# A change to a kernel

A Trainium2 kernel in raw Bass. Each change is traced through the code before it is run; then its result is given, and at the end why.

## The inputs

From the reference program:

~~~python
kernel_name = 'mk_metaformer_d1_conv_nhwc128_321da1'
~~~

The reference program's inputs, by name, type and shape:

~~~text
x: float32 [16, 128, 128, 128]
L0_conv_wq: float32 [128, 128]
L0_conv_bq: float32 [128]
L0_conv_wk: float32 [128, 128]
L0_conv_bk: float32 [128]
L0_conv_wv: float32 [128, 128]
L0_conv_bv: float32 [128]
L0_conv_wo: float32 [128, 128]
L0_conv_bo: float32 [128]
L0_conv_gamma: float32 [128]
L0_conv_beta: float32 [128]
L0_ffn_gate_w: float32 [64, 128]
L0_ffn_gate_b: float32 [64]
L0_ffn_weight1: float32 [64, 129, 512]
L0_ffn_weight2: float32 [64, 513, 128]
~~~

## The kernel

This version passes the check below. Parts that the changes do not touch are left out, as marked.

~~~python
from contextlib import ExitStack
import concourse.bass as bass
from concourse import mybir
F32 = mybir.dt.float32
U32 = mybir.dt.uint32
ALU = mybir.AluOpType
ACT = mybir.ActivationFunctionType
AX = mybir.AxisListType.X
P = 128
W = 128
TI = 4
NI = P // TI
IC = 4
NK = NI // IC
TC = TI * IC
CW = TC * W
IW = TI * W
XR = 4
NO = 3
HEADS = 8
E = 64
K = 8
EPS_C, EPS_O, EPS_T = 1e-6, 1e-5, 1e-5
SI = 8
NS = NI // SI
SW = SI * TI // 2 * P
HID = 512
HC = HID // P
L_LOAD, L_BNA, L_STA, L_U, L_TRU, L_UT, L_GRAM = 0, 6, 10, 11, 17, 18, 19
S_MUT, S_G, S_A1, S_ATT, S_WP, S_MT = 49, 51, 52, 53, 55, 56
L_MY, L_BNO, L_N, L_GB = 57, 58, 59, 60
L_BNZ, L_STZ, L_STORE = 67, 71, 66
# ... lines 33 to 44 stand in the diff
    with ExitStack() as ctx:
        def sb(name, shape, dt=F32):
            return ctx.enter_context(nc.sbuf_tensor(name, shape, dt))
        def bank(name):
            return ctx.enter_context(nc.psum_tensor(name, [P, 512], F32))
        def sem(name):
            return ctx.enter_context(nc.semaphore(name))
        U = sb("U", [P, 2, NK, CW])
        xa = sb("xa", [P, XR, CW])
        UT = sb("UT", [P, 2, IW])
        zT = sb("zT", [P, 2, IW])
        Ls = sb("Ls", [P, 2, TI * E])
        LTS = sb("LTS", [P, 2, SW])
        ident = sb("ident", [P, P])
# ... lines 59 to 78 left out
        stO = sb("stO", [P, 2, TI, 3])
# ... lines 80 to 82 left out
        CD = sb("CD", [P, 2, 2 * NS * K + NS])
        CI = sb("CI", [P, 2, NS * K], U32)
        NM = sb("NM", [P, 2, NS])
        ci = sb("ci", [P, 2, NS * K], U32)
        soff = sb("soff", [P, NS * K])
        XV = sb("XV", [P, 2, NS * K]); XT = sb("XT", [P, 2, NS * K]); XS = sb("XS", [P, 2, NS])
        tv = sb("tv", [P, K]); tp = sb("tp", [P, K], U32); tpf = sb("tpf", [P, K]); ng = sb("ng", [P, 1])
        pos = sb("pos", [P, 2 * NS * K])
        hot = sb("hot", [P, K, 2 * NS * K])
        tok8 = sb("tok8", [P, K]); e8 = sb("e8", [P, K]); eL = sb("eL", [P, 2, NS])
        sm = sb("sm", [P, 2 + 2 * NS])
# ... lines 94 to 108 stand in the diff
                return v.rearrange("p (a b) -> p a b", a=dims[0])
# ... lines 110 to 138 stand in the diff
        O = [bank(f"O{i}") for i in range(NO)]
        L, MB = LM[:, 0:TI * E], LM[:, TI * E:512]
        s_const = sem("s_const"); s_iota = sem("s_iota"); s_setup = sem("s_setup"); s_wtp = sem("s_wtp"); s_wtc = sem("s_wtc")
        s_x = [sem(f"s_x{i}") for i in range(XR)]
        s_acc = [sem(f"s_acc{i}") for i in range(2 * NK)]
        s_store = [sem(f"s_store{i}") for i in range(2 * NK)]
        s_setup_dve = sem("s_setup_dve")
        names = ("a_bn a_var a_ln a_rstd a_mu u_ready tru ut_ready gram mut muts g g_copied a1 a1s att att_s "
                 "nmx pexp prs p_ready wp wps mt mt_ready my o_bn o_var o_ln o_r o_rs n_done pool_g gb "
# ... lines 148 to 158 stand in the diff
            return c if it is None else it * 2 + c
        def cnt(b, per, extra):
            c, it = b
            base = c * per + extra
            return base if it is None else it * (2 * per) + base
        def item(b, t, lag, per=1):
            c, it = b
            off, i = divmod(t - lag, NI)
# ... lines 167 to 172 stand in the diff
        def dma_uses(b, extra=0):
            c, it = b
            base = 16 * (c // 2 + 1 + extra)
            return base if it is None else it * 16 + base
        def bodies(eng, body):
            for c in range(LOOP0):
                body((c, None))
            with eng.Fori(0, LOOPS) as it:
                body((LOOP0, it))
                body((LOOP0 + 1, it))
            for c in range(NB, LAST):
# ... lines 184 to 186 left out
        def utile(b, i, j):
            o = (i % IC) * IW + j * W
            return U[:, b[0] % 2, i // IC, o:o + W]
# ... lines 190 to 194 left out
        def _(sp):
# ... lines 196 to 204 left out
            def body(b):
                for t in range(NI):
                    if r := item(b, t, L_LOAD, IC):
                        a, k = r
                        wait(sp, S["u_ready"], cnt(a, NK, k - XR + 1))
                        bv = val(a)
                        sp.dma_start(xa[:, k % XR:k % XR + 1, :],
                                     x_v[:, bass.ds(bv, 1), k * CW:(k + 1) * CW]).then_inc(s_x[k % XR], 16)
                    if r := item(b, t, L_STORE, IC):
                        a, k = r
                        n = a[0] % 2 * NK + k
                        wait(sp, s_acc[n], dma_uses(a))
                        bv = val(a)
# ... lines 218 to 223 stand in the diff
            sp.dma_start(b1s, w1[:, W, :]).then_inc(s_bias, 16)
            sp.dma_start(b2s, w2[:, HID, :]).then_inc(s_bias, 16)
            def weights(e, n, s, first):
                if not first:
                    sp.wait_ge(R_["o"], n - WR + 1)
                sp.dma_start(wring[:, s:s + 1, 0:HID], w1v[0:W, bass.ds(e, 1), :]).then_inc(s_w[s], 16)
                sp.dma_start(wring[:, s, HID:2 * HID].rearrange("p (a c o) -> p a c o", a=1, c=HC),
                             w2v[:, bass.ds(e, 1), :, :]).then_inc(s_w[s], 16)
            for s in range(WR):
                weights(s, s, s, True)
# ... lines 234 to 241 stand in the diff
            gp.memset(ident[:, :], 0.0).then_inc(s_iota, 1)
            gp.memset(mask[:, :], 0.0).then_inc(s_iota, 1)
            gp.memset(pick[:, :, :], 0.0).then_inc(s_iota, 1)
            pool.wait_ge(s_iota, 3)
            gp.affine_select(out=ident[:, :], in_=ident[:, :], compare_op=ALU.not_equal, fill=1.0, base=0,
                             pattern=[[-1, P]], channel_multiplier=1).then_inc(s_iota, 1)
            hd = P // HEADS
            mv = mask[:, :].rearrange("p (h d) -> p h d", d=hd)
            gp.affine_select(out=mv, in_=mv, compare_op=ALU.is_ge, fill=-1e30, base=0,
                             pattern=[[-hd, HEADS], [0, hd]], channel_multiplier=1).then_inc(s_iota, 1)
            for g in range(2):
                pv = pick[:, g, :].rearrange("p (r e) -> p r e", r=2)
                gp.affine_select(out=pv, in_=pv, compare_op=ALU.not_equal, fill=1.0, base=-g * E,
                                 pattern=[[0, 2], [-1, E]], channel_multiplier=1).then_inc(s_iota, 1)
            pool.wait_ge(s_iota, 7)
            gp.affine_select(out=mv, in_=mv, compare_op=ALU.is_ge, fill=-1e30, base=hd - 1,
                             pattern=[[hd, HEADS], [0, hd]], channel_multiplier=-1).then_inc(s_iota, 1)
            for g in range(2):
                pool.wait_ge(s_iota, 8 + g)
                gp.iota(soff[g * E:(g + 1) * E, :].rearrange("p (s k) -> p s k", k=K),
                        pattern=[[2 * SI * TI // 2, NS], [0, K]], base=g, channel_multiplier=0,
                        allow_small_or_imprecise_dtypes=True).then_inc(s_iota, 1)
            pool.wait_ge(s_iota, 10)
            gp.iota(pos[:, :], pattern=[[1, 2 * NS * K]], base=0, channel_multiplier=0,
                    allow_small_or_imprecise_dtypes=True).then_inc(s_iota, 1)
# ... lines 267 to 272 stand in the diff
                        a, k = r
                        pool.wait_ge(S["a_rstd"], cnt(a, NK, k + 1))
                        wait(pool, S["trz"], cnt(a, NI, IC * k + IC - 2 * NI))
                        wait(pool, s_store[a[0] % 2 * NK + k], dma_uses(a, -1))
                        gp.tensor_tensor(chunk(a, k).rearrange("p (h w) -> p h w", w=W),
                                         xa[:, k % XR, :].rearrange("p (h w) -> p h w", w=W),
                                         rA[:, k % 2, :].unsqueeze(2).to_broadcast([P, TC, W]),
                                         ALU.mult).then_inc(S["u_ready"], 1)
                    if r := item(b, t, L_GB):
                        a, i = r
                        if i % 2 == 1:
                            p = i // 2
                            pool.wait_ge(S["n_done"], cnt(a, NI, i + 1))
                            o = p % 2 * 2 * IW
                            v = chunk(a, i // IC)[:, o:o + 2 * IW].rearrange("p (h w) -> p h w", w=W)
                            gp.tensor_tensor(v, v, gam_b, ALU.mult).then_inc(S["pool_g"], 1)
                            pool.wait_ge(S["pool_g"], cnt(a, NI // 2, p + 1))
                            gp.tensor_tensor(v, v, bet_b, ALU.add).then_inc(S["gb"], 1)
                            if p % 2 == 1:
                                k = i // IC
                                pool.wait_ge(S["gb"], cnt(a, NI // 2, p + 1))
                                bv = val(a)
# ... lines 295 to 331 stand in the diff
        def _(act):
            sc = nc.scalar
            sc.preload_act_table_set("natural_log_exp_and_others")
            def body(b):
                for t in range(NI):
                    if r := item(b, t, L_UT):
                        a, i = r
                        act.wait_ge(S["tru"], cnt(a, NI, i + 1))
                        wait(act, S["gram"], cnt(a, NI, i - 1))
                        sc.activation(UT[:, i % 2, :], T0[:, :], ACT.Copy).then_inc(S["ut_ready"], 1)
                    if r := item(b, t, L_ZT):
                        a, i = r
# ... lines 344 to 356 stand in the diff
                        sc.activation(sO[:, i % 2, :], vO[:, i % 2, :], ACT.Ln).then_inc(S["o_ln"], 1)
                        act.wait_ge(S["o_ln"], cnt(a, NI, i + 1))
                        sc.activation(rO[:, i % 2, :], sO[:, i % 2, :], ACT.Exp, scale=-0.5).then_inc(S["o_r"], 1)
                    if r := item(b, t, L_LTE):
                        a, i = r
                        act.wait_ge(S["tr2"], cnt(a, NI, i + 1))
                        s = i // SI
                        if i % SI == 0:
                            wait(act, S["seg_exp"], cnt(a, NS, s - 1))
# ... lines 366 to 371 stand in the diff
                        sc.activation(sA[:, :], vA[:, :], ACT.Ln).then_inc(S["a_ln"], 1)
                        act.wait_ge(S["a_ln"], cnt(a, NK, k + 1))
                        sc.activation(rA[:, k % 2, :], sA[:, :], ACT.Exp, scale=-0.5).then_inc(S["a_rstd"], 1)
                    if r := item(b, t, L_STZ, IC):
                        a, k = r
                        act.wait_ge(S["z_var"], cnt(a, NK, k + 1))
                        sc.activation(sZ[:, :], vZ[:, :], ACT.Ln).then_inc(S["z_ln"], 1)
                        act.wait_ge(S["z_ln"], cnt(a, NK, k + 1))
                        sc.activation(rZ[:, k % 2, :], sZ[:, :], ACT.Exp, scale=-0.5).then_inc(S["z_r"], 1)
                    if r := item(b, t, L_EXP, SI):
                        a, s = r
                        act.wait_ge(S["seg_nm"], cnt(a, NS, s + 1))
                        sc.activation(LTS[:, s % 2, :], LTS[:, s % 2, :], ACT.Exp, bias=NM[:, a[0] % 2, s:s + 1],
                                      accum_out=CD[:, a[0] % 2, 2 * NS * K + s:2 * NS * K + s + 1]).then_inc(S["seg_exp"], 1)
                    if (r := item(b, t, S_ATT, NI)):
                        a, _ = r
                        act.wait_ge(S["nmx"], cnt(a, 1, 1))
                        sc.activation(At[:, :], At[:, :], ACT.Exp, bias=mx[:, 0:1],
                                      accum_out=mx[:, 1:2]).then_inc(S["pexp"], 1)
                    if (r := item(b, t, S_TEXP, NI)):
                        a, _ = r
# ... lines 393 to 421 stand in the diff
            pe.wait_ge(s_iota, 7)
            pe.wait_ge(s_const, NCONST)
            for n, i in enumerate((0, 1, 3)):
                last = te.transpose(T0[:, n * P:(n + 1) * P], nat[:, i, :], ident[:, :])
            last.then_inc(s_wtp, 1)
            pe.wait_ge(s_setup, 1)
            te.transpose(L[:, 0:E], gwn[:, 1, :], ident[0:E, 0:E]).then_inc(s_wtp, 1)
            pe.wait_ge(s_wtc, 2)
            def product(a, i):
                if i == 0:
                    pe.wait_ge(S["mt_ready"], cnt(a, 1, 1))
                wait(pe, S["n_done"], cnt(a, NI, i - NO + 1 if i >= NO else i - 1))
# ... lines 434 to 436 left out
            def body(b):
                for t in range(NI):
                    if (r := item(b, t, L_MY)) and r[1] >= 2:
                        product(*r)
                    if r := item(b, t, L_GRAM):
# ... lines 442 to 445 left out
                        for j in range(TI):
                            v = UT[:, i % 2, j * W:(j + 1) * W]
                            last = te.matmul(G[:, 0:P], v, v, start=(i == 0 and j == 0), stop=False)
# ... lines 449 to 496 left out
                    if r := item(b, t, L_TR2):
# ... lines 498 to 500 left out
                        for j in range(TI // 2):
                            last = te.transpose(LT[:, j * P:(j + 1) * P], Ls[:, i % 2, j * P:(j + 1) * P], ident[:, :])
                        last.then_inc(S["tr2"], 1)
                    if r := item(b, t, L_LOG):
# ... lines 505 to 511 left out
                        for j in range(TI):
                            last = te.matmul(L[:, j * E:(j + 1) * E], zT[:, i % 2, j * W:(j + 1) * W], gwT[:, :],
                                             start=True, stop=True)
                        last.then_inc(S["lg"], 1)
                    if r := item(b, t, L_TRZ):
                        a, i = r
                        if i % IC == 0:
                            pe.wait_ge(s_acc[a[0] % 2 * NK + i // IC], dma_uses(a))
                        wait(pe, S["zt_ready"], cnt(a, NI, i))
                        for j in range(TI):
                            last = te.transpose(T1[:, j * W:(j + 1) * W], utile(a, i, j), ident[:, :])
# ... lines 523 to 575 stand in the diff
            dve.wait_ge(s_const, NCONST)
            chain = [0]
            def link(ins):
# ... lines 579 to 581 left out
            link(ve.tensor_scalar(hbk[:, :], bqk[:, 1, :], float(HW), None, ALU.mult))
            link(ve.tensor_reduce(gws[:, 0:1], gwn[:, 0, :], AX, ALU.add))
            link(ve.tensor_scalar(gws[:, 1:2], gws[:, 0:1], 1.0 / W, None, ALU.mult))
            ve.tensor_scalar(gwn[:, 1, :], gwn[:, 0, :], gws[:, 1:2], None, ALU.subtract).then_inc(s_setup, 1)
            dve.wait_ge(s_wtp, 1)
            ve.tensor_copy(wT[:, :, :], T0[:, 0:3 * P].rearrange("p (n f) -> p n f", n=3)).then_inc(s_wtc, 1)
# ... lines 588 to 590 left out
            def body(b):
                for t in range(NI):
# ... lines 593 to 596 left out
                    if r := item(b, t, L_BNO):
                        a, i = r
                        dve.wait_ge(S["my"], cnt(a, NI, i + 1))
                        for n in range(TI // 2):
                            last = ve.bn_stats(stO[:, i % 2, 2 * n:2 * n + 2, :].rearrange("p n s -> p (n s)"), pair(O[i % NO], n))
# ... lines 602 to 612 left out
                    if (r := item(b, t, S_TOP, NI)):
# ... lines 614 to 631 left out
                        M = 2 * NS * K
# ... lines 633 to 670 left out
                    if r := item(b, t, L_BNA):
                        a, i = r
                        k = i // IC
                        if i % IC == 0:
                            c, it = a
                            base = 16 * (2 * c + k // XR + 1)
                            dve.wait_ge(s_x[k % XR], base if it is None else it * 64 + base)
                            wait(dve, S["a_mu"], cnt(a, NK, k - 1))
                        for n in range(TI // 2):
                            j = i % IC * TI + 2 * n
                            last = ve.bn_stats(stA[:, k % 2, j:j + 2, :].rearrange("p n s -> p (n s)"), pair(xa[:, k % XR, :], j // 2))
                        last.then_inc(S["a_bn"], 1)
                    if r := item(b, t, L_STA, IC):
                        a, k = r
# ... lines 685 to 690 stand in the diff
                        if i % IC == 0:
                            dve.wait_ge(s_acc[a[0] % 2 * NK + k], dma_uses(a))
                        for n in range(TI // 2):
                            j = i % IC * TI + 2 * n
                            last = ve.bn_stats(stZ[:, k % 2, j:j + 2, :].rearrange("p n s -> p (n s)"), pair(chunk(a, k), j // 2))
                        last.then_inc(S["z_bn"], 1)
                    if r := item(b, t, L_STZ, IC):
# ... lines 698 to 707 stand in the diff
                        dve.wait_ge(S["lt_done"], cnt(a, NI, SI * s + SI))
                        if s == 0:
                            wait(dve, S["cross"], cnt(a, 1, -1))
                        dve.sem_inc(S["tick"], 1)
                        ve.max(CD[:, q, s * K:(s + 1) * K], LTS[:, s % 2, :]).then_inc(S["seg_v"], 1)
                    if (r := item(b, t, L_MAXI, SI)):
# ... lines 714 to 716 left out
                        dve.sem_inc(S["tick"], 1)
                        ve.max_index(CI[:, q, s * K:(s + 1) * K], CD[:, q, s * K:(s + 1) * K], LTS[:, s % 2, :]).then_inc(S["seg_i"], 1)
                        ve.tensor_scalar(NM[:, q, s:s + 1], CD[:, q, s * K:s * K + 1], -1.0, None, ALU.mult).then_inc(S["seg_nm"], 1)
# ... lines 720 to 730 left out
                    if (r := item(b, t, S_TOP + 1, NI)):
                        a, _ = r
                        M = 2 * NS * K
                        dve.wait_ge(S["t1"], cnt(a, 4, 4))
                        xt = XT[:, :, :].rearrange("p g n -> p (g n)").unsqueeze(1).to_broadcast([P, K, M])
# ... lines 736 to 738 left out
                    if (r := item(b, t, S_FIN, NI)):
                        a, _ = r
                        dve.wait_ge(S["texp"], cnt(a, 1, 1))
                        ve.tensor_tensor(sm[:, 2:2 + 2 * NS], eL[:, :, :].rearrange("p g n -> p (g n)"),
                                         XS[:, :, :].rearrange("p g n -> p (g n)"), ALU.mult).then_inc(S["t2"], 1)
                        dve.wait_ge(S["t2"], cnt(a, 5, 3))
                        ve.tensor_reduce(sm[:, 0:1], sm[:, 2:2 + 2 * NS], AX, ALU.add).then_inc(S["t2"], 1)
# ... lines 746 to 748 left out
                        bv = val(a)
                        for g in range(2):
                            h = slice(g * E, (g + 1) * E)
# ... lines 752 to 824 stand in the diff
    import numpy as np
    import concourse.bacc as bacc
    from concourse.bass_utils import run_bass_kernel_spmd as run
# ... lines 828 to 838 left out
~~~

## The check

Each version is built for the chip and then run in the instruction-level simulator with its race detector on. The run must end, and the outputs must be finite and agree with the reference within bounds. A version can fail by a data race, a semaphore race, a deadlock, NaN or inf, wrong values, a read of memory that it has not written, or a refusal by the build. The simulator fills memory that was never written with NaN and refuses most reads of bytes that still belong to an earlier tile.

## Change 1, to the kernel above

~~~diff
--- before.py
+++ after.py
@@ -33,12 +33,14 @@
 L_TRZ, L_ZT, L_LOG, L_SC, L_TR2, L_LTE = 70, 71, 72, 73, 73, 74
 L_MAX, L_MAXI, L_EXP = 82, 86, 87
 S_CAND, S_CROSS, S_TOP, S_TEXP, S_FIN = 111, 112, 112, 114, 115
+S_GATH, S_POOL, STEP = 70, 72, 1
 def program(nc, x, wq, bq, wk, bk, wv, wo, gamma, beta, gate_w, gate_b, w1, w2, out):
     NB = x.shape[0]
     HW = x.shape[2] * x.shape[3]
     SCALE = float(HW) ** -0.5
     LOOP0, LOOPS = 4, (NB - 4) // 2
-    LAST = NB + (S_FIN + NI - 1) // NI
+    LAST = NB + 3
+    assert LAST * NI > S_FIN + (NB - 1) * NI and LAST * NI > NB * NI + S_POOL + STEP * (NB - 1)
     x_v = x.rearrange("b c h w -> c b (h w)")
     out_v = out.rearrange("b c h w -> c b (h w)")
     rows_v = out.rearrange("b c h w -> (b c h) w")
@@ -94,15 +96,15 @@
         top8 = sb("top8", [P, K])
         TV = sb("TV", [P, NB * 4])
         TK = sb("TK", [P, NB * 4])
-        TKG = sb("TKG", [P, NB * 4], U32)
-        room = U[:, :, :, :].rearrange("p a k n -> p (a k n)")
-        used = [0]
-        def place(*dims, dt=F32, parts=P):
+        halves = [U[:, h, :, :].rearrange("p k n -> p (k n)") for h in range(2)]
+        used = [0, 0]
+        def place(h, *dims, dt=F32, parts=P):
             n = 1
             for d in dims:
                 n *= d
-            v = room[0:parts, used[0]:used[0] + n]
-            used[0] += n
+            assert used[h] + n <= NK * CW, (h, used)
+            v = halves[h][0:parts, used[h]:used[h] + n]
+            used[h] += n
             if dt is not F32:
                 v = v.bitcast(dt)
             if len(dims) == 2:
@@ -110,29 +112,29 @@
             if len(dims) == 3:
                 return v.rearrange("p (a b c) -> p a b c", a=dims[0], b=dims[1])
             return v
-        Q = place(NB, 4 * P, parts=E)
-        before = place(4, 4 * P)
-        EQ = place(2, 4, 4 * P)
-        D = place(2, 4 * P)
-        R = place(2, 4, W)
-        RC = place(2, 4, W)
-        fold = place(E)
-        FV = place(2, 4, E)
-        FW = place(2, 4, E)
-        allone = place(P)
-        tvb = place(2, 4); tkb = place(2, 4); wvb = place(2, 4); nfirst = place(2, 4)
-        idx = place(2, 4, dt=U32); idxs = place(NB * 4, dt=U32); idxq = place(2, 4, dt=U32)
-        boff = place(NB, 4); tkg_f = place(NB * 4)
-        stR = place(2, 4, 3); vR = place(2, 4); sR = place(2, 4); rR = place(2, 4)
-        junk = place(4 * P)
-        sel = place(E, NB, parts=E)
-        b1s = place(HID, parts=E); b2s = place(W, parts=E)
-        PT = place(E, NB)
-        HT = place(2, HC * NB)
-        OT = place(NB, E)
-        OB = place(2, E); OE = place(2, W, parts=E); QB = place(2, 4 * P, parts=E); C = place(2, 4 * P)
+        EQ = place(0, NB, 4, P)
+        D = place(0, 2, 4, P)
+        first = place(0, 2, 4, P)
+        before = place(0, P)
+        fold = place(0, E)
+        FW = place(0, 2, 4, E)
+        allone = place(0, P)
+        wvb = place(0, 2, 4); nfirst = place(0, 2, 4)
+        idx = place(0, NB, 4, dt=U32)
+        idxs = place(0, NB, 4, dt=U32)
+        rowf = place(0, NB, 4); boff = place(0, NB)
+        stR = place(0, 2, 4, 3); vR = place(0, 2, 4); sR = place(0, 2, 4); rR = place(0, 2, 4)
+        PT = place(0, E, NB)
+        b1s = place(1, HID, parts=E); b2s = place(1, W, parts=E)
+        b1T = place(1, HC, E); b2T = place(1, E)
+        HB = place(1, 2, HC * NB); HT = place(1, 2, HC * NB)
+        OT = place(1, NB, 2, E)
+        V = place(1, 2, 4, W)
+        CS = 4
+        C = place(1, CS, 4, W)
         WR = 8
-        wring = xa[:, :, :].rearrange("p a (b n) -> p (a b) n", n=2 * HID)
+        wring = place(1, WR, 2 * HID)
+        R = xa[:, :, :].rearrange("p a (b j w) -> p (a b) j w", j=4, w=W)
         w1v = w1.rearrange("e d h -> d e h")
         w2v = w2[:, 0:HID, :].rearrange("e (c p) o -> p e c o", p=P)
         T0, T1, G, LM, LT = (bank(n) for n in ("T0", "T1", "G", "LM", "LT"))
@@ -148,11 +150,11 @@
                  "z_bn z_var z_ln z_r trz zt_ready lg l_scaled tr2 lt_done seg_v seg_i seg_nm seg_exp "
                  "tick c1 cand cross crossed t1 t2 texp fin").split()
         S = {n: sem("s_" + n) for n in names}
-        s_tail = sem("s_tail"); s_prep = sem("s_prep"); s_bias = sem("s_bias"); s_tkg = sem("s_tkg")
-        s_rows = [sem("s_rows0"), sem("s_rows1")]; s_sc = [sem("s_sc0"), sem("s_sc1")]
+        s_tail = sem("s_tail"); s_prep = sem("s_prep"); s_bias = sem("s_bias")
+        s_rows = [sem(f"s_rows{i}") for i in range(2)]; s_sc = [sem(f"s_sc{i}") for i in range(CS)]
         s_w = [sem(f"s_w{i}") for i in range(WR)]
-        tnames = ("cols idx diag row eq eqn fv qmm q_done cn cnf idxs rbn rvar rln rr cen wv fw pmm p_done "
-                  "h ht o ot ob obt oe qb cmm c tick_pe tick_pool").split()
+        tnames = ("rowf idx diag row eq fst nf idxs rbn rvar rln rr wv cen fw pmm p_done "
+                  "bt btc h hb ht o ot xt v cmm c").split()
         R_ = {n: sem("r_" + n) for n in tnames}
         def val(b):
             c, it = b
@@ -167,6 +169,10 @@
             if it is None and not 0 <= c + off < NB:
                 return None
             return ((c + off, it), i // per) if i % per == 0 else None
+        def late(b, t, start):
+            c, it = b
+            n, rest = divmod((c - NB) * NI + t - start, STEP)
+            return n if it is None and rest == 0 and 0 <= n < NB else None
         def wait(eng, s, value):
             if not (isinstance(value, int) and value <= 0):
                 eng.wait_ge(s, value)
@@ -218,6 +224,7 @@
                         sp.dma_start(out_v[:, bass.ds(bv, 1), k * CW:(k + 1) * CW],
                                      U[:, a[0] % 2, k:k + 1, :]).then_inc(s_store[n], 16)
             bodies(sp, body)
+            sp.wait_ge(S["trz"], NB * NI)
             for n in range(2 * NK):
                 sp.wait_ge(s_store[n], 16 * (NB // 2))
             sp.sem_inc(s_tail, 1)
@@ -234,8 +241,8 @@
             with sp.Fori(1, E // WR) as g:
                 for s in range(WR):
                     weights(g * WR + s, g * WR + s, s, False)
-            for q in range(2):
-                sp.wait_ge(s_sc[q], 64 * (NB // 2))
+            for q in range(CS):
+                sp.wait_ge(s_sc[q], 64 * (NB // CS))
         @block.gpsimd
         def _(pool):
             gp = nc.gpsimd
@@ -267,6 +274,21 @@
             pool.wait_ge(s_const, NCONST)
             gam_b = gam[:, :].unsqueeze(1).to_broadcast([P, 2 * TI, W])
             bet_b = bet[:, :].unsqueeze(1).to_broadcast([P, 2 * TI, W])
+            def gather(n):
+                if n == 0:
+                    pool.wait_ge(s_tail, 1)
+                    gp.memset(before, 1.0).then_inc(s_prep, 1)
+                    gp.memset(allone, 1.0).then_inc(s_prep, 1)
+                    gp.iota(boff, pattern=[[HW, NB]], base=0, channel_multiplier=0,
+                            allow_small_or_imprecise_dtypes=True).then_inc(s_prep, 1)
+                    pool.wait_ge(s_prep, 3)
+                    gp.affine_select(out=before, in_=before, compare_op=ALU.is_gt, fill=0.0,
+                                     base=0, pattern=[[-1, P]], channel_multiplier=1).then_inc(s_prep, 1)
+                pool.wait_ge(R_["idx"], n + 1)
+                for j in range(4):
+                    gp.indirect_dma_start(out=R[:, n, j, :], out_offset=None, in_=rows_v,
+                                          in_offset=bass.IndirectOffsetOnAxis(ap=idx[:, n, j:j + 1], axis=0),
+                                          ).then_inc(s_rows[n % 2], 16)
             def body(b):
                 for t in range(NI):
                     if r := item(b, t, L_U, IC):
@@ -295,37 +317,20 @@
                                 gp.dma_start(U[:, a[0] % 2, k:k + 1, :],
                                              x_v[:, bass.ds(bv, 1), k * CW:(k + 1) * CW],
                                              accum_op=ALU.add).then_inc(s_acc[a[0] % 2 * NK + k], 16)
+                    if (n := late(b, t, S_GATH)) is not None:
+                        gather(n)
             bodies(pool, body)
-            pool.wait_ge(s_tail, 1)
-            gp.memset(before, 1.0).then_inc(s_prep, 1)
-            gp.memset(sel, 0.0).then_inc(s_prep, 1)
-            gp.memset(allone, 1.0).then_inc(s_prep, 1)
-            pool.wait_ge(s_prep, 3)
-            gp.iota(boff, pattern=[[HW // W * P // P * W, NB], [0, 4]], base=0, channel_multiplier=0,
-                    allow_small_or_imprecise_dtypes=True).then_inc(s_prep, 1)
-            gp.affine_select(out=sel, in_=sel, compare_op=ALU.not_equal, fill=1.0, base=0,
-                             pattern=[[-1, E], [0, NB]], channel_multiplier=1).then_inc(s_prep, 1)
-            for j in range(4):
-                gp.affine_select(out=before[:, j, :], in_=before[:, j, :], compare_op=ALU.is_gt, fill=0.0,
-                                 base=P * j, pattern=[[-1, 4 * P]], channel_multiplier=1).then_inc(s_prep, 1)
-            with pool.Fori(0, NB // 2) as g:
-                for q in range(2):
-                    n = g * 2 + q
-                    pool.wait_ge(R_["idx"], n + 1)
-                    pool.sem_inc(R_["tick_pool"], 1)
-                    for j in range(4):
-                        gp.indirect_dma_start(out=R[:, q, j, :], out_offset=None, in_=rows_v,
-                                              in_offset=bass.IndirectOffsetOnAxis(ap=idx[:, q, j:j + 1], axis=0),
-                                              ).then_inc(s_rows[q], 16)
-            with pool.Fori(0, NB // 2) as g:
-                for q in range(2):
-                    n = g * 2 + q
-                    pool.wait_ge(R_["c"], n + 1)
-                    pool.sem_inc(R_["tick_pool"], 1)
-                    for j in range(4):
+            for g in range(0, NB, CS):
+                for j in range(4):
+                    for n in range(g, g + CS):
+                        q = n % CS
+                        if j == 0:
+                            pool.wait_ge(R_["c"], n + 1)
+                        else:
+                            pool.wait_ge(s_sc[q], (n // CS) * 64 + j * 16)
                         gp.indirect_dma_start(out=rows_v,
-                                              out_offset=bass.IndirectOffsetOnAxis(ap=idxq[:, q, j:j + 1], axis=0),
-                                              in_=C[:, q, j * P:(j + 1) * P], in_offset=None,
+                                              out_offset=bass.IndirectOffsetOnAxis(ap=idxs[:, n, j:j + 1], axis=0),
+                                              in_=C[:, q, j, :], in_offset=None,
                                               bounds_check=NB * P * P - 1, oob_is_err=False,
                                               compute_op=ALU.add).then_inc(s_sc[q], 16)
         @block.scalar
@@ -344,13 +349,6 @@
                         act.wait_ge(S["trz"], cnt(a, NI, i + 1))
                         wait(act, S["lg"], cnt(a, NI, i - 1))
                         sc.activation(zT[:, i % 2, :], T1[:, :], ACT.Copy).then_inc(S["zt_ready"], 1)
-                    if r := item(b, t, L_N):
-                        a, i = r
-                        act.wait_ge(S["o_rs"], cnt(a, NI, i + 1))
-                        for j in range(TI):
-                            last = sc.activation(utile(a, i, j), O[i % NO][:, j * W:(j + 1) * W], ACT.Identity,
-                                                 scale=rO[:, i % 2, j:j + 1], bias=mO[:, i % 2, j:j + 1])
-                        last.then_inc(S["n_done"], 1)
                     if r := item(b, t, L_BNO):
                         a, i = r
                         act.wait_ge(S["o_var"], cnt(a, NI, i + 1))
@@ -366,6 +364,13 @@
                         o = i % SI * TI * E
                         sc.activation(LTS[:, s % 2, o:o + TI * E], LT[:, 0:TI * E], ACT.Identity,
                                       bias=gb2[:, 0:1]).then_inc(S["lt_done"], 1)
+                    if r := item(b, t, L_N):
+                        a, i = r
+                        act.wait_ge(S["o_rs"], cnt(a, NI, i + 1))
+                        for j in range(TI):
+                            last = sc.activation(utile(a, i, j), O[i % NO][:, j * W:(j + 1) * W], ACT.Identity,
+                                                 scale=rO[:, i % 2, j:j + 1], bias=mO[:, i % 2, j:j + 1])
+                        last.then_inc(S["n_done"], 1)
                     if r := item(b, t, L_STA, IC):
                         a, k = r
                         act.wait_ge(S["a_var"], cnt(a, NK, k + 1))
@@ -393,29 +398,24 @@
                         act.wait_ge(S["t1"], cnt(a, 4, 4))
                         sc.activation(e8[:, :], tv[:, :], ACT.Exp, bias=ng[:, 0:1])
                         sc.activation(eL[:, :, :], XV[:, :, 0:NS * K:K], ACT.Exp, bias=ng[:, 0:1]).then_inc(S["texp"], 1)
+                    if (n := late(b, t, S_POOL)) is not None:
+                        act.wait_ge(R_["rvar"], n + 1)
+                        sc.activation(sR[:, n % 2, :], vR[:, n % 2, :], ACT.Ln).then_inc(R_["rln"], 1)
+                        act.wait_ge(R_["rln"], n + 1)
+                        sc.activation(rR[:, n % 2, :], sR[:, n % 2, :], ACT.Exp, scale=-0.5).then_inc(R_["rr"], 1)
+                    if (n := late(b, t, S_POOL + 1)) is not None:
+                        act.wait_ge(R_["pmm"], n + 1)
+                        sc.activation(PT[:, :, n:n + 1], O[n % 2][:, 0:E].unsqueeze(2), ACT.Copy).then_inc(R_["p_done"], 1)
             bodies(act, body)
-            with act.Fori(0, NB // 2) as g:
-                for q in range(2):
-                    n = g * 2 + q
-                    act.wait_ge(R_["rvar"], n + 1)
-                    sc.activation(sR[:, q, :], vR[:, q, :], ACT.Ln).then_inc(R_["rln"], 1)
-                    act.wait_ge(R_["rln"], n + 1)
-                    sc.activation(rR[:, q, :], sR[:, q, :], ACT.Exp, scale=-0.5).then_inc(R_["rr"], 1)
-                    act.wait_ge(R_["qmm"], n + 1)
-                    sc.activation(Q[:, bass.ds(n, 1), :], O[q][0:E, :].unsqueeze(1), ACT.Copy).then_inc(R_["q_done"], 1)
-                    act.wait_ge(R_["pmm"], n + 1)
-                    sc.activation(PT[:, :, bass.ds(n, 1)], (L, LT)[q][:, 0:E].unsqueeze(2), ACT.Copy).then_inc(R_["p_done"], 1)
             with act.Fori(0, E // 2) as g:
                 for q in range(2):
                     n = g * 2 + q
-                    act.wait_ge(R_["h"], n + 1)
-                    sc.activation(HT[:, q, :], (G, O[2])[q][:, 0:HC * NB], ACT.Gelu).then_inc(R_["ht"], 1)
-            with act.Fori(0, NB // 2) as g:
-                for q in range(2):
-                    n = g * 2 + q
-                    act.wait_ge(R_["cmm"], n + 1)
-                    act.wait_ge(R_["qb"], n + 1)
-                    sc.activation(C[:, q, :], O[q][:, :], ACT.Copy).then_inc(R_["c"], 1)
+                    act.wait_ge(R_["hb"], n + 1)
+                    sc.activation(HT[:, q, :], HB[:, q, :], ACT.Gelu).then_inc(R_["ht"], 1)
+            for n in range(NB):
+                act.wait_ge(R_["cmm"], n + 1)
+                wait(act, s_sc[n % CS], n // CS * 64)
+                sc.activation(C[:, n % CS, :, :].rearrange("p j w -> p (j w)"), O[n % 2][:, :], ACT.Copy).then_inc(R_["c"], 1)
         @block.tensor
         def _(pe):
             te = nc.tensor
@@ -523,53 +523,58 @@
                         last.then_inc(S["trz"], 1)
                     if (r := item(b, t, L_MY)) and r[1] < 2:
                         product(*r)
+                    if (n := late(b, t, S_POOL)) is not None:
+                        pe.wait_ge(R_["diag"], n + 1)
+                        te.matmul(O[2][:, :], allone, D[:, n % 2, :, :].rearrange("p j w -> p (j w)"),
+                                  start=True, stop=True).then_inc(R_["row"], 1)
+                    if (n := late(b, t, S_POOL + 1)) is not None:
+                        pe.wait_ge(R_["fw"], n + 1)
+                        wait(pe, R_["p_done"], n - 1)
+                        for j in range(4):
+                            last = te.matmul(O[n % 2][:, 0:E], R[:, n, j, :], FW[:, n % 2, j, :], start=(j == 0), stop=(j == 3))
+                        last.then_inc(R_["pmm"], 1)
             bodies(pe, body)
-            pe.wait_ge(s_prep, 9)
             pe.wait_ge(s_bias, 32)
-            with pe.Fori(0, NB // 2) as g:
-                for q in range(2):
-                    n = g * 2 + q
-                    pe.wait_ge(R_["diag"], n + 1)
-                    te.matmul((T0, T1)[q][:, :], allone, D[:, q, :], start=True, stop=True).then_inc(R_["row"], 1)
-                    pe.wait_ge(R_["fv"], n + 1)
-                    for j in range(4):
-                        last = te.matmul(O[q][0:E, :], FV[:, q, j, :], EQ[:, q, j, :], start=(j == 0), stop=(j == 3))
-                    last.then_inc(R_["qmm"], 1)
-                    pe.wait_ge(R_["fw"], n + 1)
-                    for j in range(4):
-                        last = te.matmul((L, LT)[q][:, 0:E], RC[:, q, j, :], FW[:, q, j, :], start=(j == 0), stop=(j == 3))
-                    last.then_inc(R_["pmm"], 1)
+            for c in range(HC):
+                te.transpose(G[:, c * E:(c + 1) * E], b1s[:, c * P:(c + 1) * P], ident[0:E, 0:E])
+            te.transpose(G[:, HC * E:(HC + 1) * E], b2s, ident[0:E, 0:E]).then_inc(R_["bt"], 1)
+            pe.wait_ge(R_["btc"], 1)
             pe.wait_ge(R_["p_done"], NB)
-            def experts(g):
+            def hidden(n, s, uses):
+                pe.wait_ge(s_w[s], uses)
+                for c in range(HC):
+                    last = te.matmul((G, O[2])[s % 2][:, c * NB:(c + 1) * NB], wring[:, s, c * P:(c + 1) * P],
+                                     PT[:, bass.ds(n, 1), :], start=True, stop=True)
+                last.then_inc(R_["h"], 1)
+            def output(n, s):
+                pe.wait_ge(R_["ht"], n + 1)
+                wait(pe, R_["ot"], n - 1)
+                for c in range(HC):
+                    last = te.matmul((T0, T1)[s % 2][:, 0:NB], wring[:, s, HID + c * P:HID + (c + 1) * P],
+                                     HT[:, s % 2, c * NB:(c + 1) * NB], start=(c == 0), stop=(c == HC - 1))
+                last.then_inc(R_["o"], 1)
+            hidden(0, 0, 32)
+            for s in range(1, WR):
+                hidden(s, s, 32)
+                output(s - 1, s - 1)
+            with pe.Fori(1, E // WR) as g:
                 for s in range(WR):
-                    q = s % 2
-                    n = g * WR + s
-                    pe.wait_ge(s_w[s], g * 32 + 32)
-                    for c in range(HC):
-                        h = (G, O[2])[q][:, c * NB:(c + 1) * NB]
-                        te.matmul(h, wring[:, s, c * P:(c + 1) * P], PT[:, bass.ds(n, 1), :], start=True, stop=False)
-                        last = te.matmul(h, b1s[:, c * P:(c + 1) * P], sel[:, bass.ds(n, 1), :], start=False, stop=True)
-                    last.then_inc(R_["h"], 1)
-                    pe.wait_ge(R_["ht"], n + 1)
-                    wait(pe, R_["ot"], n - 1)
-                    for c in range(HC):
-                        te.matmul((T0, T1)[q][:, 0:NB], wring[:, s, HID + c * P:HID + (c + 1) * P],
-                                  HT[:, q, c * NB:(c + 1) * NB], start=(c == 0), stop=False)
-                    te.matmul((T0, T1)[q][:, 0:NB], b2s, sel[:, bass.ds(n, 1), :], start=False, stop=True).then_inc(R_["o"], 1)
-            experts(0)
-            with pe.Fori(1, E // WR) as g:
-                experts(g)
-            with pe.Fori(0, NB // 2) as g:
-                for q in range(2):
-                    n = g * 2 + q
-                    pe.wait_ge(R_["ob"], n + 1)
-                    pe.sem_inc(R_["tick_pe"], 1)
-                    te.transpose((T0, T1)[q][0:E, 0:P], OB[:, q, :], ident[:, :]).then_inc(R_["obt"], 1)
-                    pe.wait_ge(R_["qb"], n + 1)
-                    for j in range(4):
-                        last = te.matmul(O[q][:, j * P:(j + 1) * P], QB[:, q, j * P:(j + 1) * P], OE[:, q, :],
-                                         start=True, stop=True)
-                    last.then_inc(R_["cmm"], 1)
+                    hidden(g * WR + s, s, g * 32 + 32)
+                    output(g * WR + s - 1, (s - 1) % WR)
+            output(E - 1, WR - 1)
+            pe.wait_ge(R_["ot"], E)
+            def turn(n):
+                te.transpose((T0, T1)[n % 2][:, 0:P], OT[:, n, :, :].rearrange("p g e -> p (g e)"), ident[:, :]).then_inc(R_["xt"], 1)
+            turn(0)
+            for n in range(NB):
+                if n + 1 < NB:
+                    wait(pe, R_["v"], n)
+                    turn(n + 1)
+                pe.wait_ge(R_["v"], n + 1)
+                wait(pe, R_["c"], n - 1)
+                for j in range(4):
+                    last = te.matmul(O[n % 2][:, j * P:(j + 1) * P], EQ[:, n, j, :], V[:, n % 2, j, :], start=True, stop=True)
+                last.then_inc(R_["cmm"], 1)
         @block.vector
         def _(dve):
             ve = nc.vector
@@ -685,6 +690,10 @@
                         dve.wait_ge(S["a_bn"], cnt(a, NI, IC * k + IC))
                         wait(dve, S["u_ready"], cnt(a, NK, k - 1))
                         ve.tensor_scalar(vA[:, :], stA[:, k % 2, :, 2], 1.0 / W, EPS_C, ALU.mult, ALU.add).then_inc(S["a_var"], 1)
+                    if r := item(b, t, L_BNO):
+                        a, i = r
+                        dve.wait_ge(S["o_r"], cnt(a, NI, i + 1))
+                        ve.scalar_tensor_tensor(mO[:, i % 2, :], stO[:, i % 2, :, 1], -1.0, rO[:, i % 2, :], ALU.mult, ALU.mult).then_inc(S["o_rs"], 1)
                     if r := item(b, t, L_BNZ):
                         a, i = r
                         k = i // IC
@@ -698,10 +707,6 @@
                         a, k = r
                         dve.wait_ge(S["z_bn"], cnt(a, NI, IC * k + IC))
                         ve.tensor_scalar(vZ[:, :], stZ[:, k % 2, :, 2], 1.0 / W, EPS_T, ALU.mult, ALU.add).then_inc(S["z_var"], 1)
-                    if r := item(b, t, L_BNO):
-                        a, i = r
-                        dve.wait_ge(S["o_r"], cnt(a, NI, i + 1))
-                        ve.scalar_tensor_tensor(mO[:, i % 2, :], stO[:, i % 2, :, 1], -1.0, rO[:, i % 2, :], ALU.mult, ALU.mult).then_inc(S["o_rs"], 1)
                     if r := item(b, t, L_MAX, SI):
                         a, s = r
                         q = a[0] % 2
@@ -752,73 +757,75 @@
                             ve.tensor_scalar(TV[h, bass.ds(bv * 4, 4)], e8[h, g * 4:g * 4 + 4], sm[h, 1:2], None, ALU.mult)
                             last = ve.tensor_copy(TK[h, bass.ds(bv * 4, 4)], tok8[h, g * 4:g * 4 + 4])
                         last.then_inc(S["fin"], 1)
+                    if (n := late(b, t, S_GATH)) is not None:
+                        if n == 0:
+                            dve.wait_ge(s_prep, 4)
+                            ve.tensor_tensor(fold, ident[:, 0:E], ident[:, E:2 * E], ALU.add)
+                        dve.wait_ge(S["fin"], n + 1)
+                        ve.tensor_scalar(rowf[:, n, :], TK[:, n * 4:n * 4 + 4], boff[:, n:n + 1], None, ALU.add).then_inc(R_["rowf"], 1)
+                        dve.wait_ge(R_["rowf"], n + 1)
+                        ve.tensor_copy(idx[:, n, :], rowf[:, n, :]).then_inc(R_["idx"], 1)
+                    if (n := late(b, t, S_POOL)) is not None:
+                        q = n % 2
+                        ve.tensor_tensor(D[:, q, :, :], ident[:, :].unsqueeze(1).to_broadcast([P, 4, P]),
+                                         TK[:, n * 4:n * 4 + 4].unsqueeze(2).to_broadcast([P, 4, P]), ALU.mult).then_inc(R_["diag"], 1)
+                        dve.wait_ge(s_rows[q], 64 * (n // 2 + 1))
+                        for m in range(2):
+                            last = ve.bn_stats(stR[:, q, 2 * m:2 * m + 2, :].rearrange("p n s -> p (n s)"),
+                                               R[:, n, 2 * m:2 * m + 2, :].rearrange("p h w -> p w h"))
+                        last.then_inc(R_["rbn"], 1)
+                        dve.wait_ge(R_["rbn"], n + 1)
+                        ve.tensor_scalar(vR[:, q, :], stR[:, q, :, 2], 1.0 / W, EPS_T, ALU.mult, ALU.add).then_inc(R_["rvar"], 1)
+                        ve.tensor_tensor(R[:, n, :, :], R[:, n, :, :], stR[:, q, :, 1].unsqueeze(2).to_broadcast([P, 4, W]),
+                                         ALU.subtract).then_inc(R_["cen"], 1)
+                        dve.wait_ge(R_["rr"], n + 1)
+                        ve.tensor_tensor(wvb[:, q, :], TV[:, n * 4:n * 4 + 4], rR[:, q, :], ALU.mult).then_inc(R_["wv"], 1)
+                        dve.wait_ge(R_["wv"], n + 1)
+                        wait(dve, R_["pmm"], n - 1)
+                        ve.tensor_tensor(FW[:, q, :, :], fold.unsqueeze(1).to_broadcast([P, 4, E]),
+                                         wvb[:, q, :].unsqueeze(2).to_broadcast([P, 4, E]), ALU.mult).then_inc(R_["fw"], 1)
+                    if (n := late(b, t, S_POOL + 1)) is not None:
+                        q = n % 2
+                        dve.wait_ge(R_["row"], n + 1)
+                        ve.tensor_tensor(EQ[:, n, :, :], O[2][:, :].rearrange("p (j w) -> p j w", j=4),
+                                         TK[:, n * 4:n * 4 + 4].unsqueeze(2).to_broadcast([P, 4, P]), ALU.is_equal).then_inc(R_["eq"], 1)
+                        dve.wait_ge(R_["eq"], n + 1)
+                        ve.tensor_tensor(first[:, q, :, :], EQ[:, n, :, :], before.unsqueeze(1).to_broadcast([P, 4, P]),
+                                         ALU.mult).then_inc(R_["fst"], 1)
+                        dve.wait_ge(R_["fst"], n + 1)
+                        ve.tensor_reduce(nfirst[:, q, :], first[:, q, :, :], AX, ALU.add).then_inc(R_["nf"], 1)
+                        dve.wait_ge(R_["nf"], 2 * n + 1)
+                        ve.tensor_scalar(nfirst[:, q, :], nfirst[:, q, :], 0.5, float(1 << 20), ALU.is_gt, ALU.mult).then_inc(R_["nf"], 1)
+                        dve.wait_ge(R_["nf"], 2 * n + 2)
+                        ve.tensor_tensor(idxs[:, n, :], nfirst[:, q, :], rowf[:, n, :], ALU.add).then_inc(R_["idxs"], 1)
             bodies(dve, body)
-            dve.wait_ge(s_tail, 1)
-            dve.wait_ge(s_prep, 9)
-            ve.tensor_tensor(fold, ident[:, 0:E], ident[:, E:2 * E], ALU.add).then_inc(s_tkg, 1)
-            dve.wait_ge(S["fin"], NB)
-            ve.tensor_tensor(tkg_f, TK[:, :], boff.rearrange("p a b -> p (a b)"), ALU.add).then_inc(s_tkg, 1)
-            dve.wait_ge(s_tkg, 2)
-            ve.tensor_copy(TKG[:, :], tkg_f).then_inc(s_tkg, 1)
-            dve.wait_ge(s_tkg, 3)
-            with dve.Fori(0, NB // 2) as g:
-                for q in range(2):
-                    n = g * 2 + q
-                    ve.tensor_copy(tvb[:, q, :], TV[:, bass.ds(n * 4, 4)])
-                    ve.tensor_copy(tkb[:, q, :], TK[:, bass.ds(n * 4, 4)]).then_inc(R_["cols"], 1)
-                    ve.tensor_copy(idx[:, q, :], TKG[:, bass.ds(n * 4, 4)]).then_inc(R_["idx"], 1)
-                    dve.wait_ge(R_["cols"], n + 1)
-                    for j in range(4):
-                        last = ve.tensor_scalar(D[:, q, j * P:(j + 1) * P], ident[:, :], tkb[:, q, j:j + 1], None, ALU.mult)
-                    last.then_inc(R_["diag"], 1)
-                    for j in range(4):
-                        ve.tensor_scalar(FV[:, q, j, :], fold, tvb[:, q, j:j + 1], None, ALU.mult)
-                    dve.wait_ge(R_["row"], n + 1)
-                    for j in range(4):
-                        last = ve.tensor_scalar(EQ[:, q, j, :], (T0, T1)[q][:, :], tkb[:, q, j:j + 1], None, ALU.is_equal)
-                    last.then_inc(R_["fv"], 1)
-                    dve.wait_ge(R_["fv"], n + 1)
-                    for j in range(4):
-                        ve.tensor_tensor_reduce(junk, EQ[:, q, j, :], before[:, j, :], 1.0, 0.0, ALU.mult, ALU.add,
-                                                nfirst[:, q, j:j + 1]).then_inc(R_["cn"], 1)
-                        dve.wait_ge(R_["cn"], n * 4 + j + 1)
-                    ve.tensor_scalar(nfirst[:, q, :], nfirst[:, q, :], 0.5, float(1 << 20), ALU.is_gt, ALU.mult).then_inc(R_["cnf"], 1)
-                    dve.wait_ge(R_["cnf"], n + 1)
-                    ve.tensor_tensor(idxs[:, bass.ds(n * 4, 4)], nfirst[:, q, :], tkg_f[:, bass.ds(n * 4, 4)], ALU.add).then_inc(R_["idxs"], 1)
-                    dve.wait_ge(s_rows[q], g * 64 + 64)
-                    for m in range(2):
-                        last = ve.bn_stats(stR[:, q, 2 * m:2 * m + 2, :].rearrange("p n s -> p (n s)"),
-                                           R[:, q, 2 * m:2 * m + 2, :].rearrange("p h w -> p w h"))
-                    last.then_inc(R_["rbn"], 1)
-                    dve.wait_ge(R_["rbn"], n + 1)
-                    ve.tensor_scalar(vR[:, q, :], stR[:, q, :, 2], 1.0 / W, EPS_T, ALU.mult, ALU.add).then_inc(R_["rvar"], 1)
-                    ve.tensor_tensor(RC[:, q, :, :], R[:, q, :, :], stR[:, q, :, 1].unsqueeze(2).to_broadcast([P, 4, W]), ALU.subtract)
-                    dve.wait_ge(R_["rr"], n + 1)
-                    ve.tensor_tensor(wvb[:, q, :], tvb[:, q, :], rR[:, q, :], ALU.mult).then_inc(R_["wv"], 1)
-                    dve.wait_ge(R_["wv"], n + 1)
-                    for j in range(4):
-                        last = ve.tensor_scalar(FW[:, q, j, :], fold, wvb[:, q, j:j + 1], None, ALU.mult)
-                    last.then_inc(R_["fw"], 1)
-            with dve.Fori(0, E // 2) as g:
-                for q in range(2):
-                    n = g * 2 + q
-                    dve.wait_ge(R_["o"], n + 1)
-                    ve.tensor_copy(OT[:, :, bass.ds(n, 1)], (T0, T1)[q][:, 0:NB].unsqueeze(2)).then_inc(R_["ot"], 1)
-            dve.wait_ge(R_["ot"], E)
-            dve.wait_ge(R_["q_done"], NB)
-            dve.wait_ge(R_["idxs"], NB)
-            def spread(g):
-                for q in range(2):
-                    n = g * 2 + q
-                    wait(dve, s_sc[q], g * 64)
-                    ve.tensor_copy(OB[:, q:q + 1, :], OT[:, bass.ds(n, 1), :]).then_inc(R_["ob"], 1)
-                    ve.tensor_copy(idxq[:, q, :], idxs[:, bass.ds(n * 4, 4)])
-                    ve.tensor_copy(QB[:, q:q + 1, :], Q[:, bass.ds(n, 1), :])
-                    dve.wait_ge(R_["obt"], n + 1)
-                    ve.tensor_copy(OE[:, q, :], (T0, T1)[q][0:E, 0:P]).then_inc(R_["qb"], 1)
-            spread(0)
-            with dve.Fori(1, NB // 2) as g:
-                spread(g)
+            dve.wait_ge(R_["bt"], 1)
+            ve.tensor_copy(b1T, G[:, 0:HC * E].rearrange("p (c e) -> p c e", e=E))
+            ve.tensor_copy(b2T, G[:, HC * E:(HC + 1) * E]).then_inc(R_["btc"], 1)
+            dve.wait_ge(R_["btc"], 1)
+            def hidden(n, s):
+                dve.wait_ge(R_["h"], n + 1)
+                ve.tensor_tensor(HB[:, s % 2, :].rearrange("p (c b) -> p c b", b=NB),
+                                 (G, O[2])[s % 2][:, 0:HC * NB].rearrange("p (c b) -> p c b", b=NB),
+                                 b1T[:, :, bass.ds(n, 1)].to_broadcast([P, HC, NB]), ALU.add).then_inc(R_["hb"], 1)
+            def output(n, s):
+                dve.wait_ge(R_["o"], n + 1)
+                ve.tensor_tensor(OT[:, :, :, bass.ds(n, 1)],
+                                 (T0, T1)[s % 2][:, 0:NB].unsqueeze(2).unsqueeze(3).to_broadcast([P, NB, 2, 1]),
+                                 b2T[:, bass.ds(n, 1)].unsqueeze(2).unsqueeze(3).to_broadcast([P, NB, 2, 1]), ALU.add).then_inc(R_["ot"], 1)
+            hidden(0, 0)
+            hidden(1, 1)
+            output(0, 0)
+            with dve.Fori(1, E // 2) as g:
+                for s in range(2):
+                    hidden(g * 2 + s, s)
+                    output(g * 2 + s - 1, 1 - s)
+            output(E - 1, 1)
+            for n in range(NB):
+                dve.wait_ge(R_["xt"], n + 1)
+                wait(dve, R_["cmm"], n - 1)
+                ve.tensor_tensor(V[:, n % 2, :, :], (T0, T1)[n % 2][:, 0:P].unsqueeze(1).to_broadcast([P, 4, W]),
+                                 TV[:, n * 4:n * 4 + 4].unsqueeze(2).to_broadcast([P, 4, W]), ALU.mult).then_inc(R_["v"], 1)
 _INS = ["x", "L0_conv_wq", "L0_conv_bq", "L0_conv_wk", "L0_conv_bk", "L0_conv_wv", "L0_conv_wo", "L0_conv_gamma",
         "L0_conv_beta", "L0_ffn_gate_w", "L0_ffn_gate_b", "L0_ffn_weight1", "L0_ffn_weight2"]
 def kernel(**inputs):
~~~

### Trace

1. Diff, in order.
- Constants: S_GATH=70, S_POOL=72, STEP=1, LAST=NB+3, an assert.
- Buffers: tail buffers go into the two halves of U. `R` becomes a view of `xa` with one slot per sample, and `wring` moves from `xa` into half 1.
- Semaphores: `s_rows` stays two, `s_sc` becomes CS=4, `tnames` is renewed.
- `late` is added. SP gains a wait on `trz`.
- Pool: gathers move into the body and scatters are unrolled.
- ACT: `L_N` moves later, the pooling activations enter the body, and HT, C are redone.
- PE: row matmul into O[2], pooling matmul into O[n%2], bias transposes into G, an expert pipeline, turns in T0/T1.
- DVE: `o_rs` moves before BNZ, the late blocks are added, the expert and V code is new.

2. Space. Each half holds NK*CW = 8*2048 = 16384 floats. `R` takes 8192 floats of `xa`, 512 per sample, so at most 16 samples; take NB=16. Half 0: EQ 8192, D 1024, first 1024, before 128, fold 64, FW 512, allone 128, PT 1024 and a few hundred small ones, about 12.4K. Half 1: 512+128+256+64+128+128+2048+1024+2048+8192 = 14528. Both fit.

3. Schedule. `late` gives n = (c-16)*32 + t - start. In global steps, gather n runs at 582+n and pool n at 584+n. The second pool part runs at 585+n, ending at 600. LAST*NI = 608, so all fit. In the Fori bodies c is 4 or 5 with `it` set, and `late` returns None. `fin` of sample 15 is at step 480+115 = 595, before gather 15 at 597.

4. Is U free when the tail writes it? The last stores are issued at step 574 and the last `trz` is at 581. SP waits `S["trz"]` for 512 and all stores before `s_tail`. DVE also reads U in `L_BNZ`, last at 578. PE's TR2 at step 581 handles i=28, whose input comes from a DVE scaling at step 581, behind that bn_stats in the DVE FIFO. The PE wait for it is in left-out lines, so this link is likely but unseen. For half 0, `o_rs` of sample 15 at step 569 follows the sample 14 read at 546, and the stores depend on it.

5. Can step 582 deadlock? DVE waits `s_prep` 4, Pool gives it after `s_tail`, and SP gives that after PE step 581 and the stores. Those need DVE only up to step 581. No cycle.

6. Gather semaphores. Gather n increments `s_rows[n % 2]` four times by 16. DVE pool n waits `64 * (n // 2 + 1)`. Can gather n+2 already be in flight then? At DVE step 584 the block for gather 2 comes first and increments `idx` to 3; pool 0 then waits `s_rows[0]` for 64. Pool's gather 2 waits only `idx` 3. So gathers 0 and 2 may both feed the semaphore while 64 is awaited. The Trainium skill's DMA page warns of exactly this: two DMAs in flight on one semaphore can meet the earlier one's wait before its data has landed. Nothing printed orders them except their common issuing queue, and completion on it is not ordered. This is a possible fault, dependent on completion order.

7. The row bank, O[2]. PE at pool n:
`pe.wait_ge(R_["diag"], n + 1)`, then a matmul into `O[2][:, :]` incrementing `row`.
DVE reads it in the S_POOL+1 block: `dve.wait_ge(R_["row"], n + 1)`, then `ve.tensor_tensor(EQ[:, n, :, :], O[2]...`.
First trips:
- Step 584: DVE writes D(0), diag=1. PE writes row 0 into O[2], row=1.
- Step 585, DVE: the S_POOL block comes first and writes D(1), diag=2. It then waits for rows, does statistics, waits `rr` and writes FW(1). Only afterwards does the S_POOL+1 block read O[2] for EQ(0).
- Step 585, PE: the S_POOL block with n=1 also comes first. Its one wait is diag>=2, already met, and it overwrites O[2] with row 1.
Does any wait hold PE back until `eq` 1? PE never waits on `eq`. Its preceding instruction is the row 0 matmul of step 584, since the S_POOL+1 block has not yet run with any n. So PE's write of row 1 and DVE's read for EQ(0) are unordered, and the write normally comes first.

8. Middle and last trips. At step 592 PE writes row 8 after diag=9. DVE increments that before its EQ(7) read. The PE wait for `fw` 7 at step 591 precedes EQ(6) on DVE, so it does not protect EQ(7) either. At n=15 the write of row 15 meets EQ(14) in the same way. Only EQ(15) has no successor in the pooling phase. The hazard recurs fifteen times, and the second access shares bank and quadrants as well as bytes.

9. Other late buffers. D(2) overwrites D(0) at step 586, after EQ(0) waited `row` 1. FW(n) waits `pmm` n-1. PE's O[n%2] waits `p_done` n-1. RC is gone; R is centred in place, and PE waits `fw`, which DVE increments after that subtraction. DVE reads TK after `fin`.

10. Experts. PE writes the hidden bank of n+2 after `output(n + 1)`, which waits `ht` n+2, so `hb` of n is done. The T0/T1 bank of n waits `ot` n-1. G's bias transposes are copied before `btc` 1, and PE waits for it. `btc` is one increment on the later of two DVE copies, in FIFO order. Turn n+1 waits `v` n, which frees its T bank. O[n%2] waits `c` n-1. C slots wait `s_sc` for n//4*64, and scatters of one slot are serial. The operands are on engines that may use PSUM.

11. Weighing. The shared `s_rows` count is reached slightly earlier but depends on how completions of one queue interleave. The O[2] overwrite has no ordering edge on any schedule, and program order on both engines pushes the write ahead of the read. The forecast is a data race on PSUM bank O[2] between PE's row matmul for n+1 and DVE's `is_equal` for n, with a semaphore race on `s_rows` as the second candidate.

Verdict before the run: it fails with a data race (chance of passing: 4 in 100).

### Result

The version failed with a semaphore race.

~~~text
SemaphoreRace: DVE (I-16597) waits for semaphore $202 s_rows0 >= 64, which can be met by Pool (I-1528) (incremented it to 16), Pool (I-1531) (incremented it to 32), Pool (I-1534) (incremented it to 48), Pool (I-1537) (incremented it to 64) and also by Pool (I-1554) (incremented it to 80), Pool (I-1557) (incremented it to 96), Pool (I-1560) (incremented it to 112), Pool (I-1563) (incremented it to 128): on hardware the wait may pass after either.
~~~

## Trying a fix

Step 6 found this: `s_rows0 >= 64` on DVE is sample 0's wait; Pool's 16 to 64 are gather 0, its 80 to 128 gather 2. Four semaphores put the next user behind the wait. Step 7's `O[2]` overwrite is mended too, with a wait on `eq`.

~~~diff
--- before.py
+++ after.py
@@ -152,5 +152,5 @@
         S = {n: sem("s_" + n) for n in names}
         s_tail = sem("s_tail"); s_prep = sem("s_prep"); s_bias = sem("s_bias")
-        s_rows = [sem(f"s_rows{i}") for i in range(2)]; s_sc = [sem(f"s_sc{i}") for i in range(CS)]
+        s_rows = [sem(f"s_rows{i}") for i in range(4)]; s_sc = [sem(f"s_sc{i}") for i in range(CS)]
         s_w = [sem(f"s_w{i}") for i in range(WR)]
         tnames = ("rowf idx diag row eq fst nf idxs rbn rvar rln rr wv cen fw pmm p_done "
@@ -289,5 +289,5 @@
                     gp.indirect_dma_start(out=R[:, n, j, :], out_offset=None, in_=rows_v,
                                           in_offset=bass.IndirectOffsetOnAxis(ap=idx[:, n, j:j + 1], axis=0),
-                                          ).then_inc(s_rows[n % 2], 16)
+                                          ).then_inc(s_rows[n % 4], 16)
             def body(b):
                 for t in range(NI):
@@ -526,4 +526,5 @@
                     if (n := late(b, t, S_POOL)) is not None:
                         pe.wait_ge(R_["diag"], n + 1)
+                        wait(pe, R_["eq"], n)
                         te.matmul(O[2][:, :], allone, D[:, n % 2, :, :].rearrange("p j w -> p (j w)"),
                                   start=True, stop=True).then_inc(R_["row"], 1)
@@ -770,5 +771,5 @@
                         ve.tensor_tensor(D[:, q, :, :], ident[:, :].unsqueeze(1).to_broadcast([P, 4, P]),
                                          TK[:, n * 4:n * 4 + 4].unsqueeze(2).to_broadcast([P, 4, P]), ALU.mult).then_inc(R_["diag"], 1)
-                        dve.wait_ge(s_rows[q], 64 * (n // 2 + 1))
+                        dve.wait_ge(s_rows[n % 4], 64 * (n // 4 + 1))
                         for m in range(2):
                             last = ve.bn_stats(stR[:, q, 2 * m:2 * m + 2, :].rearrange("p n s -> p (n s)"),
~~~

Gather n+4 needs `idx` n+5, which DVE raises two steps after its wait for sample n, so every uncounted increment follows that wait. Row n now follows EQ(n-1); DVE reaches that read without needing row n, so no cycle appears. Two more semaphores after number 202 should fit in 256. The remaining risk is an ordering in left-out lines, such as the last U reads, hidden by the first report. Chance of passing: 80 in 100.

The patched version passed the check.

The run confirms that the patched version passes with both edits together (not run on a chip). The semaphore edit cures the reported fault and adds no wait: gathers n to n+2 may still overlap. Gather n+3 needs `idx` n+4, which DVE raises after its wait for sample n. The `eq` wait puts row n's matmul after the read for `EQ(n-1)`, and with it the pooling matmuls for n-1 that follow in PE's queue. No run showed an `O[2]` race or tested either edit alone, so that hunk's need rests on the code.

## Why change 1 failed

For a wait for at least a count, an increment that the wait did not count is safe when it is ordered after the wait or after the increments that it counted. Gather 2 was ordered after neither. Before the change, DVE raised `idx` for n+2 only after its `s_rows[q]` wait for n.

The Trainium skill's DMA page gives the chip's side: two DMAs in flight on one semaphore can fill an earlier wait, with stale data seen on trn2. A chip could so feed stale `R` to `bn_stats` (not run).

The trace in hindsight. Step 11 went wrong. Step 6 had found the pair, the count 64 and the missing edge. Step 11 then ranked it second because it "depends on how completions of one queue interleave". The check objects to a wait that unordered increments which it does not count can also meet, so no bad interleaving has to occur in the run.

The `O[2]` overwrite of steps 7 and 8 follows from the code, but no run showed it.

Step 10 misstates one edge. PE issues `hidden(n+2)` after `output(n)`, hence after `ht` n+1, not after `output(n + 1)`. `ht` n+1 still implies that `hb` of n is done, so the conclusion holds.

To carry over. When DMA issue is moved ahead of its consumer, count how many groups can be in flight per completion semaphore at each wait. Treat a wait as a fault if a later group, ordered neither after it nor after the increments it counts, can also meet it, even if the bad completion order looks unlikely.
